# A change to a kernel

A Trainium2 kernel in raw Bass. Each change is traced through the code before it is run; then its result is given, and at the end why.

## The inputs

From the reference program:

~~~python
kernel_name = 'mk_adaln_attn_ffn_d1_seqx_r8_9083c5'
~~~

The reference program's inputs, by name, type and shape:

~~~text
x: float32 [64, 32, 128]
cond_1024: float32 [64, 128]
mask_Bx1x1xS_ff0: float32 [64, 1, 1, 32]
L0_cond_c_attn_w: float32 [128, 384]
L0_cond_c_attn_b: float32 [384]
L0_cond_c_proj_w: float32 [128, 128]
L0_cond_c_proj_b: float32 [128]
L0_cond_uk_w: float32 [128, 128]
L0_cond_uk_b: float32 [128]
L0_cond_uv_w: float32 [128, 128]
L0_cond_uv_b: float32 [128]
L0_attn_q_proj_w: float32 [128, 128]
L0_attn_k_proj_w: float32 [128, 128]
L0_attn_v_proj_w: float32 [128, 128]
L0_attn_b_proj_w: float32 [4, 128]
L0_attn_q_conv_w: float32 [128, 4]
L0_attn_k_conv_w: float32 [128, 4]
L0_attn_v_conv_w: float32 [128, 4]
L0_attn_fir_short_w: float32 [4, 32, 7]
L0_attn_fir_long_w: float32 [4, 32, 31]
L0_attn_alpha: float32 [4, 1]
L0_attn_gmix_w1: float32 [256, 128]
L0_attn_gmix_b1: float32 [256]
L0_attn_gmix_w2: float32 [16, 256]
L0_attn_gmix_b2: float32 [16]
L0_attn_o_norm_w: float32 [32]
L0_attn_o_proj_w: float32 [128, 128]
L0_cond2_WQ_w: float32 [128, 1024]
L0_cond2_WQ_b: float32 [1024]
L0_cond2_WK_w: float32 [128, 1024]
L0_cond2_WK_b: float32 [1024]
L0_cond2_WV_w: float32 [128, 1024]
L0_cond2_WV_b: float32 [1024]
L0_cond2_WO_w: float32 [1024, 128]
L0_cond2_WO_b: float32 [128]
L0_ffn_router_w: float32 [8, 128]
L0_ffn_router_b: float32 [8]
L0_ffn_fc1_w: float32 [8, 512, 128]
L0_ffn_fc1_b: float32 [8, 512]
L0_ffn_fc2_w: float32 [8, 128, 512]
L0_ffn_fc2_b: float32 [8, 128]
L0_ffn_layer_scale: float32 [8, 128]
~~~

## The kernel

This version passes the check below. Parts that the changes do not touch are left out, as marked.

~~~python
import numpy as np
import concourse.bass as bass
from concourse import mybir
from contextlib import ExitStack
NB, L, D = 64, 32, 128
N = NB * L
P = 128
T = N // P
J = P // L
CH = 4
NC = N // CH
H1, D1 = 16, 8
# ... lines 13 to 16 left out
C3 = H3 * D3 // P
K3 = L + 2
E, HID = 8, 512
HC = HID // P
CAP = int(1.2 * (N // E + 1))
SLOTS = E * CAP
TH, NH = T // 2, N // 2
AREA_A = 15200
AREA = AREA_A + 19744
XROWS = SLOTS + 2 * N
SP = -(-SLOTS // P)
YROWS = 3 * N + SLOTS
PADW = L + 3
NEG = -1e30
# ... lines 31 to 37 stand in the diff
           ("bpT", H2), ("gw1T", 2 * D), ("gw2T", 2 * H1), ("opT", D), ("wq3", C3 * P), ("wk3", C3 * P),
           ("wv3", C3 * P), ("wo3", C3 * P), ("rwT", E),
           ("cwq", 4), ("cwk", 4), ("cwv", 4),
           ("firs", 7), ("firl", 31), ("gb1", 2), ("onw", 1), ("bq3", C3), ("bk3", C3), ("bv3", C3), ("bo3", 1),
           ("fb1", E * HC), ("fb2", E), ("lsc", E),
           ("gb2r", H1), ("alphar", 4), ("rbr", E)]
def offsets(fields):
    at, out = 0, {}
    for name, width in fields:
        out[name] = (at, width)
        at += width
    return out, at
def program(nc, xT, w, cst, mask, fc1, fc2, xscr, yscr, nscr, vscr, uscr, zscr, out):
    fp32, i32 = mybir.dt.float32, mybir.dt.int32
    ALU, ACT, AX = mybir.AluOpType, mybir.ActivationFunctionType, mybir.AxisListType
# ... lines 53 to 55 left out
    with ctx:
# ... lines 57 to 62 left out
        XT = sb("XT", N)
        hT = sb("hT", N)
# ... lines 65 to 71 left out
        PS = ctx.enter_context(nc.psum_tensor("PS", [P, 8, 512], fp32))
# ... lines 73 to 75 left out
        def cs(name, a=0, b=None):
            o, n = co[name]
            return Cn[:, o + a:o + (n if b is None else b)]
# ... lines 79 to 81 left out
        def small(n):
            a = small_at[0]
            small_at[0] += n
            return SM[:, a:a + n]
        ident = cs("ident")
        def br(at, n):
            return AR[:, AREA_A + at:AREA_A + at + n]
        def bank(i, cols=512, at=0):
            return PS[:, i, at:at + cols]
# ... lines 91 to 105 left out
        mx1 = small(2 * H1).rearrange("p (r h) -> p r h", r=2)
        sm1 = small(H1)
        rs1 = small(H1)
# ... lines 109 to 131 left out
        beta, nk, nq, cf1, cf2 = (small(TH * H2).rearrange("p (h t) -> p h t", h=H2) for _ in range(5))
        gate, mu, sd, bmx = (small(TH * 16).rearrange("p (t r h) -> p t r h", t=TH, r=4) for _ in range(4))
        lmx, oms = (small(TH * 4).rearrange("p (t h) -> p t h", t=TH) for _ in range(2))
# ... lines 135 to 141 left out
        PTc = ar(6848, 512)
        PTd = ar(7360, 1024).rearrange("p (h i q) -> p h i q", h=H3, i=2)
        aT3 = ar(8384, 1024).rearrange("p (c n) -> p c n", c=C3)
        Pie3 = ar(9408, 64).rearrange("p (j h) -> p j h", j=J)
        PiT3 = AR[0:64, 9472:9600]
        YT = ar(9600, 128)
        EZ = ar(12304, SP * (D + 1)).rearrange("p (a c) -> p a c", a=SP)
        Y = ar(10240, T * (D + 1)).rearrange("p (t c) -> p t c", t=T)
        FW = br(0, 8192).rearrange("p (e s n) -> p e s n", e=E, s=2)
        mx3, sm3, rs3 = small(H3), small(H3), small(H3)
        LG = small(T * E).rearrange("p (t e) -> p t e", t=T)
        lm = small(T)
        OH = small(2 * T * E).rearrange("p (s t e) -> p s t e", s=2, t=T)
        tq = small(T * E).rearrange("p (t e) -> p t e", t=T)
# ... lines 156 to 164 stand in the diff
        XGT = ar(776, 2 * CAP).rearrange("p (r n) -> p r n", r=2)
        GH = ar(776 + 2 * CAP, 2 * HC * CAP).rearrange("p (r m n) -> p r m n", r=2, m=HC)
        YE = ar(776 + 10 * CAP, 2 * CAP).rearrange("p (r n) -> p r n", r=2)
        YO = ar(776 + 12 * CAP, 768).rearrange("p (r s c) -> p r s c", r=2, s=3)
# ... lines 169 to 174 stand in the diff
        s_img, s_imgsb = sem("img_ps"), sem("img_sb")
        s_qp, s_kp, s_qsw, s_ksw = sem("q_ps"), sem("k_ps"), sem("q_swz"), sem("k_swz")
        s_zero, s_k00 = sem("zeroed"), sem("k_img_slot")
        s_vie, s_z1p, s_z1 = sem("vie"), sem("z1_ps"), sem("z1_sb")
        s_ak, s_ak3, s_z2p, s_z2s, s_z2d, s_z2 = sem("ak_ps"), sem("ak_sb"), sem("z2_ps"), sem("z2_sb"), sem("z2_dram"), sem("z2_in")
        s_mk = sem("mask_sum")
        a_kx, a_s, a_s1, a_mx, a_s3, a_p, a_pn, a_xr = (sem(f"a_{n}") for n in ("kx", "s", "s1", "mx", "s3", "p", "pn", "xr"))
        a_pie, a_t, a_pt, a_v, a_vt, a_vx, a_pv, a_at, a_h, a_hs = (
            sem(f"a_{n}") for n in ("pie", "t", "pt", "v", "vt", "vx", "pv", "at", "h", "hs"))
        ch_v, ch_a = sem("dve_chain"), sem("act_chain")
        b_full, b_free = [sem(f"b_full{i}") for i in range(2)], [sem(f"b_free{i}") for i in range(2)]
        (b_pad, b_cv, b_silu, b_qm, b_qa, b_sq, b_coef, b_vb, b_gsc, b_vd, b_u0, b_nd, b_pn, b_solved, b_ud,
         b_fm, b_fa, b_fl, b_st, b_dev, b_dd, b_ddsq, b_dsq, b_std, b_stds, b_ee, b_exp, b_wts, b_mixp, b_mix, b_osq, b_ors, b_on,
         b_utm) = (sem(f"b_{n}") for n in (
             "pad cv silu qm qa sq coef vb gsc vd u0 nd pn solved ud fm fa fl st dev dd ddsq dsq std stds ee exp wts "
             "mixp mix osq ors on utm").split())
        (c_q, c_qs, c_k, c_ks, c_kx, c_t, c_ts, c_s, c_s1, c_mx, c_s3, c_p, c_pn, c_ptc, c_pie, c_ptd, c_pit, c_pits, c_pv, c_at,
         c_y, c_ys, c_yt, c_ytm, c_lg, c_zero) = (sem(f"c_{n}") for n in (
             "q qs k ks kx t ts s s1 mx s3 p pn ptc pie ptd pit pits pv at y ys yt ytm lg zero").split())
        (d_ex, d_exps, d_oh, d_cum, d_slot, d_sc, d_xt, d_xts, d_f1, d_f1s, d_f2, d_ye, d_yt, d_yts, d_x1t, d_x1s, d_out, d_fin,
         d_xz, d_fw, d_zt, d_yz, d_di) = (sem(f"d_{n}") for n in (
             "ex exps oh cum slot sc xt xts f1 f1s f2 ye yt yts x1t x1s out fin xz fw zt yz di").split())
# ... lines 197 to 205 left out
        def use(half, name, n=0):
            i = USES.index((half, name, n))
            return 6 + i % 2, b_full[i % 2], b_free[i % 2], i // 2 + 1
        def await_full(eng, *u):
            b, full, _, n = use(*u)
            eng.wait_ge(full, n)
            return b
        def await_freed(eng, *u):
            _, _, free, n = use(*u)
# ... lines 215 to 218 left out
        def _(sp):
# ... lines 220 to 257 left out
            sp.dma_start(xscr[0:full, :].rearrange("(a p) c -> p a c", p=P), EZ[:, 0:full // P, :]).then_inc(d_xz, 16)
            sp.dma_start(xscr[full:SLOTS, :], EZ[0:SLOTS - full, full // P, :]).then_inc(d_xz, 16)
            for a in range(0, 2 * N, 4 * P):
                sp.dma_start(yscr[a:a + 4 * P, :].rearrange("(a p) c -> p a c", p=P), EZ[:, 0:4, 0:D]).then_inc(d_yz, 16)
            sp.wait_ge(d_sc, 16 * 2 * T)
            for e in range(E):
                if e >= 2:
                    sp.wait_ge(d_di, e - 1)
                for s, (a, b) in enumerate(RPARTS):
                    sp.dma_start(XG[0:b - a, e % 2, s, :], xscr[e * CAP + a:e * CAP + b, :]).then_inc(d_xg[e % 2], 16)
            for r in range(2):
                sp.wait_ge(d_yd[r], 16 * 3 * E // 2)
            for c in range(CH):
                for s in range(2):
                    sp.dma_start(YG[:, s, 4 * c:4 * c + 4, :], yscr[s * N + c * NC:s * N + (c + 1) * NC, :].rearrange("(t p) c -> p t c", p=P)).then_inc(d_ga[c], 16)
# ... lines 273 to 277 left out
        def _(pool):
# ... lines 279 to 286 left out
            pool.tensor_tensor(vie, vimg[:, :].rearrange("p (b o) -> p b o", o=1).broadcast_to([P, NB, H1]),
                               cs("hm16").rearrange("p (o h) -> p o h", o=1).broadcast_to([P, NB, H1]), ALU.mult).then_inc(s_vie, 1)
            pool.wait_ge(s_am, 16 * J)
            pool.tensor_tensor(Mk[:, :, :], Mk[:, :, :], cs("nonc").rearrange("p (o k) -> p o k", o=1).broadcast_to([P, T, K1]), ALU.add).then_inc(s_mk, 1)
            hm4 = cs("hm4").rearrange("p (o h u) -> p o h u", o=1, u=1).broadcast_to([P, G1, 4, K1])
# ... lines 292 to 304 left out
            def shift(t):
                pool.wait_ge(a_mx, t + 1)
                pool.tensor_tensor(S2[:, t % 2], S2[:, t % 2], mx1[:, t % 2].rearrange("p (h o) -> p h o", o=1).broadcast_to([P, H1, K1]),
                                   ALU.subtract).then_inc(a_s3, 1)
            def values(t):
# ... lines 310 to 312 left out
                pool.tensor_tensor(Vx1[:, t % 2], Vt1, cs("hmv").rearrange("p (o c) -> p o c", o=1).broadcast_to([P, J, P]),
# ... lines 314 to 347 left out
            def deviations(half):
                pool.wait_ge(b_st, half + 1)
                for t in range(TH):
                    pool.tensor_tensor(DV[:, t].rearrange("p r (h c) -> p (r h) c", h=H2), BR[:, t, 0:3].rearrange("p r h c -> p (r h) c"),
                                       mu[:, t, 0:3].rearrange("p r (h o) -> p (r h) o", o=1).broadcast_to([P, 12, D2]), ALU.subtract).then_inc(b_dev, 1)
# ... lines 353 to 358 left out
            def zero3():
                pool.wait_ge(a_h, T)
                pool.wait_ge(a_s, T)
                pool.memset(kx3, 0.0).then_inc(c_zero, 1)
                pool.memset(EZ[:, :, 0:D], 0.0).then_inc(d_zt, 1)
                pool.tensor_copy(EZ[:, :, D], cs("empty")).then_inc(d_zt, 1)
                pool.tensor_copy(Y[:, :, D], cs("tok")).then_inc(c_zero, 1)
            def shift3(t):
                pool.wait_ge(c_mx, t + 1)
                pool.tensor_tensor(Sc, Sc, mx3.rearrange("p (h o) -> p h o", o=1).broadcast_to([P, H3, K3]), ALU.subtract).then_inc(c_s3, 1)
            def diag3(t):
                pool.wait_ge(c_ptc, t + 1)
                if t >= 1:
                    pool.wait_ge(c_pv, t)
                pool.tensor_tensor(PTd, PTc.rearrange("p (h o q) -> p h o q", h=H3, o=1).broadcast_to([P, H3, 2, L]),
                                   cs("jm2").rearrange("p (o i u) -> p o i u", o=1, u=1).broadcast_to([P, H3, 2, L]), ALU.mult).then_inc(c_ptd, 1)
            def tile3(t, pieces=()):
                if t >= 1:
                    diag3(t - 1)
                if t < T:
# ... lines 379 to 384 stand in the diff
                      (lambda h: short_sum(h, 5, 7),), (), (), (deviations,))
            for piece in PIECES[0]:
                piece(0)
            for i in range(1, TH):
                tile1(TH + 1 + i, PIECES[i])
            mix(0)
            zero3()
            for t in range(TH):
                tile3(t, PIECES[t])
# ... lines 394 to 407 stand in the diff
                pool.wait_ge(d_yts, e + 1)
                for s, (a, b) in enumerate(RPARTS):
                    pool.indirect_dma_start(out=yscr, out_offset=bass.IndirectOffsetOnAxis(ap=gI[0:b - a, 3 * e + s:3 * e + s + 1], axis=0),
                                            in_=YO[0:b - a, e % 2, s, :], in_offset=None).then_inc(d_yd[e % 2], 16)
        @block.tensor
        def _(pe):
            mm = pe.matmul
            def q_proj(n):
                pe.wait_ge(s_x[n], 16)
                mm(bank(n if n < 2 else 6), wt("wqkv", 0, D), XT[:, n * NC:(n + 1) * NC], start=True, stop=True).then_inc(s_qp, 1)
            def k_proj(n):
                mm(bank(2 + n if n < 2 else 7), wt("wqkv", D, 2 * D), XT[:, n * NC:(n + 1) * NC], start=True, stop=True).then_inc(s_kp, 1)
            pe.wait_ge(s_w, 16)
            mm(bank(4, NB), wt("ukT"), wt("condT"), start=True, stop=True)
            mm(bank(4, NB, NB), wt("uvT"), wt("condT"), start=True, stop=True).then_inc(s_img, 1)
# ... lines 423 to 426 left out
            for t in range(T):
                if t % 4 == 0 and t >= 8:
                    pe.wait_ge(s_z1, t // 4 - 1)
                ins = mm(PS[0:64, 6 + (t // 4) % 2, (t % 4) * P:(t % 4 + 1) * P], vie[:, J * t:J * t + J, :], wt("cproj"), start=True, stop=True)
                if t % 4 == 3:
                    ins.then_inc(s_z1p, 1)
            def image_values():
                pe.wait_ge(s_wb, 16)
                pe.wait_ge(s_z1, 4)
                for i, name in enumerate(("wk3", "wv3")):
                    for c in range(C3):
                        ins = mm(bank(6 + i, NB, NB * c), wt(name, c * P, (c + 1) * P), wt("condT"), start=True, stop=True)
                ins.then_inc(s_ak, 1)
            def image_output(r):
# ... lines 441 to 443 left out
                for i in range(8):
                    h = 8 * r + i
                    o = 64 * (h % 2)
                    ins = mm(PS[0:64, 6 + (h % 2), (i // 2) * P:(i // 2 + 1) * P], av3[o:o + 64, (h // 2) * NB:(h // 2 + 1) * NB],
                             wt("wo3", (h // 2) * P, (h // 2 + 1) * P)[o:o + 64], start=True, stop=True)
                ins.then_inc(s_z2p, 1)
            def scores(t):
# ... lines 451 to 456 left out
                for g in range(G1):
                    ins = mm(PS[:, g // 2, (g % 2) * 132:(g % 2 + 1) * 132], Qd[:, g, (t % TH) * P:(t % TH + 1) * P],
                             Kx[:, t % 2, g].rearrange("p h k -> p (h k)"), start=True, stop=True)
                ins.then_inc(a_s, 1)
            def v_rows(t):
# ... lines 462 to 466 left out
                for j in range(J):
                    ins = mm(PS[:, 3, j * P:(j + 1) * P], Xr[:, j].rearrange("p o n -> p (o n)"),
# ... lines 469 to 479 left out
            def weigh(t):
# ... lines 481 to 484 left out
                for j in range(J):
                    for g in range(G1):
                        ins = mm(PS[32 * g:32 * g + 32, 5, 32 * j:32 * j + 32], Vx1[:, t % 2, j, 32 * g:32 * g + 32],
                                 PT1[:, t % 2, g, 32 * j:32 * j + 32], start=True, stop=True)
                ins.then_inc(a_pv, 1)
            def project(t):
                pe.wait_ge(a_at, t + 1)
                mm(PS[:, 4, P:2 * P], Z1[:, t, :], PiT1[0:64, t % 2], start=True, stop=False)
                mm(PS[:, 4, P:2 * P], wt("cproj"), aT1[:, t % 2], start=False, stop=True).then_inc(a_h, 1)
# ... lines 494 to 513 left out
            def take(half, name, n=0):
                b, _, free, count = use(half, name, n)
                if count > 1:
                    pe.wait_ge(free, count - 1)
# ... lines 518 to 520 left out
            def proj(half):
# ... lines 522 to 524 left out
                for i, name in ((2, "v"), (1, "k"), (0, "q")):
                    for c in range(2):
# ... lines 527 to 529 left out
                        filled(mm(bank(b), wt(name + "pT"), hT[:, n * NC:(n + 1) * NC], start=True, stop=True), half, name, c)
            def v_turn(half):
# ... lines 532 to 539 left out
                for t in range(TH):
                    n = TH * half + t
                    ins = mm(bank(b, H2, H2 * t), hT[:, n * P:(n + 1) * P], wt("bpT"), start=True, stop=True)
                filled(ins, half, "beta")
            def norms(half):
                for i, name in ((1, "nk"), (0, "nq")):
                    pe.wait_ge(b_sq, 2 * half + 2 - i)
                    b = take(half, name)
                    for t in range(TH):
                        ins = mm(bank(b, H2, H2 * t), sqr[i][:, t * P:(t + 1) * P], cs("hm2"), start=True, stop=True)
                    filled(ins, half, name)
            def gram(half, name, lhs, rhs):
                for h in range(H2):
                    b = take(half, name, h)
                    for t in range(TH):
                        for f in range(2):
                            c0 = t * P + 64 * f
                            ins = mm(PS[64 * f:64 * f + 64, b, 64 * t:64 * t + 64], lhs[32 * h:32 * h + 32, c0:c0 + 64],
                                     rhs[32 * h:32 * h + 32, c0:c0 + 64], start=True, stop=True)
# ... lines 559 to 564 left out
            def gates(half):
                for n in range(4):
                    m, c = n // 2, n % 2
                    b = take(half, "g1", n)
                    filled(mm(bank(b), wt("gw1T", m * P, (m + 1) * P), hT[:, (2 * half + c) * NC:(2 * half + c + 1) * NC], start=True, stop=True), half, "g1", n)
# ... lines 570 to 572 left out
                for t in range(TH):
                    for m in range(2):
                        ins = mm(bank(b, H1, H1 * t), g1T[:, m, t * P:(t + 1) * P], wt("gw2T", m * H1, (m + 1) * H1), start=(m == 0), stop=(m == 1))
# ... lines 576 to 585 left out
            def read_out(half):
                pe.wait_ge(b_utm, 16 * (half + 1))
                for n in range(4):
                    c, f = n // 2, n % 2
                    b = take(half, "o", n)
                    for i in range(4):
                        for h in range(H2):
                            ins = mm(PS[64 * f:64 * f + 64, b, i * P + 32 * h:i * P + 32 * h + 32], GA[64 * f:64 * f + 64, h, 4 * c + i, :],
                                     UT[64 * f:64 * f + 64, h, 4 * c + i, :], start=True, stop=True)
                    filled(ins, half, "o", n)
            def out_proj(half):
# ... lines 597 to 602 left out
                for c in range(2):
                    await_freed(pe, half, "ot", c)
                    b = take(half, "op", c)
                    filled(mm(bank(b), wt("opT"), OT[:, c * NC:(c + 1) * NC], start=True, stop=True), half, "op", c)
            def proj3(t, name, done):
                x = XT[:, t * P:(t + 1) * P]
                for c in range(C3):
                    if name == "wk3" and c % 4 == 0:
                        pe.wait_ge(c_qs, 2 * t + 1 + c // 4)
                    ins = mm(PS[:, c // 4, (c % 4) * P:(c % 4 + 1) * P], wt(name, c * P, (c + 1) * P), x, start=True, stop=True)
# ... lines 613 to 619 left out
            def weigh3(t):
# ... lines 621 to 623 left out
                if t >= 1:
                    pe.wait_ge(c_ytm, t)
                    pe.wait_ge(c_lg, t)
                for f in range(2):
                    for h in range(H3):
                        o = 64 * (h % 2)
                        ins = mm(PS[o:o + 64, 4 + f, (h // 2) * 64:(h // 2 + 1) * 64], kt3[64 * f:64 * f + 64, 64 * h:64 * h + 64],
# ... lines 631 to 637 left out
            def scores3(t):
# ... lines 639 to 641 left out
                for j in range(J):
                    for c in range(C3):
                        ins = mm(PS[32 * j:32 * j + 32, 2 + c // 4, (c % 4) * 68:(c % 4 + 1) * 68], qs[:, c, 32 * j:32 * j + 32],
                                 kx3[:, c, j].rearrange("p h k -> p (h k)"), start=True, stop=True)
                ins.then_inc(c_s, 1)
            def output3(t):
                pe.wait_ge(c_at, 2 * t + 2)
                mm(bank(4, P), Z2[:, t * P:(t + 1) * P], PiT3, start=True, stop=False)
                for c in range(C3):
                    ins = mm(bank(4, P), wt("wo3", c * P, (c + 1) * P), aT3[:, c, :], start=False, stop=(c == C3 - 1))
                ins.then_inc(c_y, 1)
            def turn3(t):
                pe.wait_ge(c_ys, t + 1)
                pe.transpose(bank(5, P), YT, ident)
                mm(bank(5, E, P), YT, wt("rwT"), start=True, stop=True).then_inc(c_yt, 1)
# ... lines 657 to 676 left out
            for t in range(TH):
                tile1(t)
                if t in (1, 3):
                    image_output(t // 2)
            PIECES = ((proj,), (v_turn,), (norms,), (couplings,), (readings,), (gates, filters_turn), (), (read_out,))
            for t in range(TH, TH + 2):
                tile1(t)
            for piece in PIECES[0]:
                piece(0)
            for i in range(1, TH):
                tile1(TH + 1 + i, PIECES[i])
            tile1(T + 1)
            out_proj(0)
            pe.wait_ge(s_z2, 16)
# ... lines 691 to 702 stand in the diff
                for i in range(4):
# ... lines 704 to 710 stand in the diff
                if e:
                    pe.wait_ge(d_xts, e)
                for s, (a, b) in enumerate(RPARTS):
                    ins = pe.transpose(bank(0, b - a, a), XG[0:b - a, e % 2, s, 0:D], cs("ident")[0:b - a, 0:b - a])
                ins.then_inc(d_xt, 1)
            def hidden(e):
                pe.wait_ge(d_xts, e + 1)
                for m in range(HC):
                    if e:
                        pe.wait_ge(d_f1s, HC * (e - 1) + m + 1)
                    mm(bank(1 + m, CAP), FW[:, e, 0, m * P:(m + 1) * P], XGT[:, e % 2], start=True, stop=True).then_inc(d_f1, 1)
            def result(e):
                if e:
                    pe.wait_ge(d_ye, e)
                for m in range(HC):
                    pe.wait_ge(d_f1s, HC * e + m + 1)
                    ins = mm(bank(5, CAP), FW[:, e, 1, m * P:(m + 1) * P], GH[:, e % 2, m], start=(m == 0), stop=(m == HC - 1))
                ins.then_inc(d_f2, 1)
            def rows_out(e):
# ... lines 730 to 732 left out
                for s, (a, b) in enumerate(RPARTS):
# ... lines 734 to 736 left out
            for e in range(E):
                hidden(e)
                if e < E - 1:
# ... lines 740 to 743 left out
            rows_out(E - 1)
        @block.scalar
        def _(act):
# ... lines 747 to 761 left out
            def softexp(t):
# ... lines 763 to 765 left out
                A(P1[:, t % 2].rearrange("p h k -> p (h k)"), S2[:, t % 2].rearrange("p h k -> p (h k)"), ACT.Exp).then_inc(a_p, 1)
# ... lines 767 to 855 left out
            def gate_exp(half):
                act.wait_ge(b_ee, half + 1)
                A(gate, gate, ACT.Exp).then_inc(b_exp, 1)
# ... lines 859 to 873 left out
            def softexp3(t):
# ... lines 875 to 877 left out
                A(P3.rearrange("p h k -> p (h k)"), Sc.rearrange("p h k -> p (h k)"), ACT.Exp).then_inc(c_p, 1)
# ... lines 879 to 889 left out
            def out3(t):
# ... lines 891 to 893 left out
                A(Y[:, t, 0:D], bank(5, P), ACT.Copy).then_inc(c_ytm, 1)
            def tile3(t, pieces=()):
                if t < T:
                    if t == 0:
                        act.wait_ge(c_zero, 1)
# ... lines 899 to 936 left out
                      (lambda h: short_taps(h, 5, 7),), (gelus, rows_out), (), (variances,))
            for t in range(TH, TH + 2):
                tile1(t)
            for piece in PIECES[0]:
                piece(0)
            for i in range(1, TH):
                tile1(TH + 1 + i, PIECES[i])
            tile1(T + 1)
            for rest in (delta_variance, gate_exp, finish):
                rest(0)
            for t in range(TH):
                tile3(t, PIECES[t])
            for rest in (delta_variance, gate_exp, finish):
# ... lines 950 to 957 stand in the diff
                    A(GH[:, e % 2, m], bank(1 + m, CAP), ACT.Gelu, bias=wt("fb1", e * HC + m, e * HC + m + 1)).then_inc(d_f1s, 1)
        @block.vector
        def _(dve):
            chain = [0]
            def link(ins):
                chain[0] += 1
                ins.then_inc(ch_v, 1)
                dve.wait_ge(ch_v, chain[0])
            def q_swizzle(n):
                dve.wait_ge(s_qp, n + 1)
                qps = bank(n if n < 2 else 6).rearrange("p (t j n) -> p t j n", j=J, n=L)
                s = n % 2
                if n >= 2:
# ... lines 971 to 982 left out
            def mask1(t):
                dve.wait_ge(a_s, t + 1)
                for i in range(2):
                    dve.scalar_tensor_tensor(out=S2[:, t % 2, 8 * i:8 * i + 8, :], in0=PS[:, i, 0:264].rearrange("p (h k) -> p h k", h=8),
                                             scalar=float(1.0 / np.sqrt(np.float32(D1))),
                                             in1=cs("c01").rearrange("p (o k) -> p o k", o=1).broadcast_to([P, 8, K1]),
# ... lines 989 to 991 left out
                dve.tensor_reduce(mx1[:, t % 2], S2[:, t % 2], AX.X, ALU.max).then_inc(a_mx, 1)
# ... lines 993 to 998 left out
            def norm1(t):
                dve.wait_ge(a_p, t + 1)
                link(dve.tensor_reduce(sm1, P1[:, t % 2], AX.X, ALU.add))
                link(dve.reciprocal(rs1, sm1))
# ... lines 1003 to 1007 left out
                dve.tensor_tensor(Pie1[:, t % 2], sm1.rearrange("p (o h) -> p o h", o=1).broadcast_to([P, J, H1]),
                                  cs("jm4").rearrange("p (j o) -> p j o", o=1).broadcast_to([P, J, H1]), ALU.mult).then_inc(a_pie, 1)
# ... lines 1010 to 1034 left out
            def coefficients(half):
                for name in ("beta", "nk", "nq"):
                    await_freed(dve, half, name)
                dve.reciprocal(nq, nq)
                link(dve.reciprocal(nk, nk))
                link(dve.tensor_tensor(cf1, beta, nk, ALU.mult))
                dve.tensor_tensor(cf2, cf1, nk, ALU.mult).then_inc(b_coef, 1)
            def couple(half, name, lag=None):
                G, m = (GN, "maskn") if name == "gn" else (GA, "maska")
                for h in range(H2):
                    b = await_full(dve, half, name, h)
                    freed(dve.tensor_tensor(G[:, h], bank(b).rearrange("p (t n) -> p t n", n=64),
                                            cs(m).rearrange("p (o n) -> p o n", o=1).broadcast_to([P, TH, 64]), ALU.mult), half, name, h)
# ... lines 1048 to 1078 left out
            def stats(half):
# ... lines 1080 to 1082 left out
                for g in range(2):
                    t = slice(4 * g, 4 * g + 4)
                    x = BR[:, t, 0:3].rearrange("p t r h c -> p t (r h) c")
                    dve.tensor_reduce(bmx[:, t, 0:3].rearrange("p t r h -> p t (r h)"), x, AX.X, ALU.max)
                    link(dve.tensor_reduce(mu[:, t, 0:3].rearrange("p t r h -> p t (r h)"), x, AX.X, ALU.add))
                dve.tensor_scalar(mu[:, :, 0:3], mu[:, :, 0:3], 1.0 / D2, None, ALU.mult).then_inc(b_st, 1)
            def spreads(half):
                dve.wait_ge(b_dsq, TH * (half + 1))
                for g in range(2):
                    t = slice(4 * g, 4 * g + 4)
                    dve.tensor_reduce(sd[:, t, 0:3].rearrange("p t r h -> p t (r h)"), DV[:, t].rearrange("p t r (h c) -> p t (r h) c", h=H2), AX.X, ALU.add)
            def delta_stats(half):
                for n in range(4):
                    c, f = n // 2, n % 2
                    b = await_full(dve, half, "o", n)
                    o = slice(64 * f, 64 * f + 64)
# ... lines 1099 to 1102 left out
                for g in range(2):
                    t = slice(4 * g, 4 * g + 4)
                    link(dve.tensor_reduce(mu[:, t, 3], BR[:, t, 3], AX.X, ALU.add))
                    link(dve.tensor_scalar(mu[:, t, 3], mu[:, t, 3], 1.0 / D2, None, ALU.mult))
                    dve.tensor_tensor(DD[:, t], BR[:, t, 3], mu[:, t, 3].rearrange("p t (h o) -> p t h o", o=1).broadcast_to([P, 4, H2, D2]),
                                      ALU.subtract).then_inc(b_dd, 1)
                link(dve.tensor_reduce(bmx[:, :, 3], BR[:, :, 3], AX.X, ALU.max))
            def mixture(half):
                for g in range(2):
                    dve.wait_ge(b_ddsq, 2 * half + g + 1)
                    ins = dve.tensor_reduce(sd[:, 4 * g:4 * g + 4, 3], DD[:, 4 * g:4 * g + 4], AX.X, ALU.add)
# ... lines 1114 to 1121 left out
                link(dve.tensor_reduce(lmx, gate.rearrange("p t r h -> p t h r"), AX.X, ALU.max))
                bc = lambda x: x.rearrange("p t (o h) -> p t o h", o=1).broadcast_to([P, TH, 4, H2])
                dve.tensor_tensor(gate, gate, bc(lmx), ALU.subtract).then_inc(b_ee, 1)
            def mixed(half):
                bc = lambda x: x.rearrange("p t (o h) -> p t o h", o=1).broadcast_to([P, TH, 4, H2])
                dve.wait_ge(b_exp, half + 1)
                link(dve.tensor_reduce(lmx, gate.rearrange("p t r h -> p t h r"), AX.X, ALU.add))
                link(dve.reciprocal(lmx, lmx))
                dve.tensor_tensor(gate, gate, bc(lmx), ALU.mult).then_inc(b_wts, 1)
                dve.wait_ge(b_wts, half + 1)
                for r in (1, 2, 3):
                    for g in range(2):
                        t = slice(4 * g, 4 * g + 4)
# ... lines 1135 to 1140 left out
            def normalise(half):
                dve.wait_ge(b_osq, half + 1)
                link(dve.tensor_reduce(oms, OS, AX.X, ALU.add))
                dve.tensor_scalar(oms, oms, 1.0 / D2, 1e-5, ALU.mult, ALU.add).then_inc(b_ors, 1)
                dve.wait_ge(b_ors, 2 * half + 2)
                link(dve.reciprocal(oms, oms))
# ... lines 1147 to 1154 left out
            def keys3(t):
                dve.wait_ge(c_ks, 2 * t + 2)
                if t == 0:
                    dve.wait_ge(c_zero, 1)
                else:
                    dve.wait_ge(c_s, t)
                for f in range(2):
                    o = slice(64 * f, 64 * f + 64)
# ... lines 1163 to 1165 left out
            def mask3(t):
# ... lines 1167 to 1169 left out
                for i in range(2):
                    dve.scalar_tensor_tensor(out=Sc[:, 8 * i:8 * i + 8, :], in0=PS[:, 2 + i, 0:272].rearrange("p (h k) -> p h k", h=8), scalar=1.0 / 8.0,
                                             in1=cs("band").rearrange("p (o k) -> p o k", o=1).broadcast_to([P, 8, K3]), op0=ALU.mult, op1=ALU.add).then_inc(c_s1, 1)
                dve.wait_ge(c_s1, 2 * t + 2)
                dve.tensor_reduce(mx3, Sc, AX.X, ALU.max).then_inc(c_mx, 1)
            def norm3(t):
                dve.wait_ge(c_p, t + 1)
                link(dve.tensor_reduce(sm3, P3, AX.X, ALU.add))
                link(dve.reciprocal(rs3, sm3))
# ... lines 1179 to 1183 left out
                dve.tensor_tensor(Pie3, sm3.rearrange("p (o h) -> p o h", o=1).broadcast_to([P, J, H3]),
                                  cs("jm4").rearrange("p (j o) -> p j o", o=1).broadcast_to([P, J, H3]), ALU.mult).then_inc(c_pie, 1)
# ... lines 1186 to 1189 left out
            def logits3(t):
                dve.wait_ge(c_ytm, t + 1)
                dve.tensor_tensor(LG[:, t], bank(5, E, P), wt("rbr"), ALU.add).then_inc(c_lg, 1)
# ... lines 1193 to 1219 left out
            PIECES = {3: (coefficients, lambda h: couple(h, "gn", 20),), 4: (lambda h: couple(h, "ga"),), 7: (stats, gate_in, delta_stats, spreads)}
            BETWEEN = (lambda h: convolve(h, 2, "v"), lambda h: long_filter(h, 0, 5), lambda h: long_filter(h, 10, 15),
                       lambda h: long_filter(h, 28, 31), lambda h: solve(h, 0, 3), lambda h: solve(h, 6, 10), lambda h: solve(h, 15, 21), lambda h: None)
            INSIDE = (None, lambda h: convolve(h, 1, "k"), lambda h: long_filter(h, 5, 10), lambda h: long_filter(h, 15, 20), None,
                      lambda h: solve(h, 3, 6), lambda h: solve(h, 10, 15), lambda h: solve(h, 21, L - 1))
            BETWEEN[0](0)
            for i in range(1, TH):
                tile1(TH + 1 + i, PIECES.get(i, ()), INSIDE[i])
                BETWEEN[i](0)
            for rest in (mixture, mixed, normalise, residual):
                rest(0)
            zero_pads(1)
            for t in range(TH):
                tile3(t, PIECES.get(t, ()), INSIDE[t])
# ... lines 1234 to 1286 stand in the diff
            def rows_in(e):
                dve.wait_ge(d_xt, e + 1)
                if e >= 2:
# ... lines 1290 to 1296 stand in the diff
                dve.tensor_copy(gI[:, 3 * e:3 * e + 3], g).then_inc(d_di, 1)
            def result(e):
                dve.wait_ge(d_f2, e + 1)
                link(dve.tensor_scalar(YE[:, e % 2], bank(5, CAP), wt("fb2", e, e + 1), wt("lsc", e, e + 1), ALU.add, ALU.mult))
                dve.tensor_tensor(YE[:, e % 2], YE[:, e % 2], XGT[:, e % 2], ALU.add).then_inc(d_ye, 1)
            def rows_out(e):
                dve.wait_ge(d_yt, e + 1)
                if e >= 2:
                    dve.wait_ge(d_yd[e % 2], 16 * 3 * (e // 2))
                for s, (a, b) in enumerate(RPARTS):
                    ins = dve.tensor_copy(YO[0:b - a, e % 2, s, :], PS[0:b - a, 6, s * P:(s + 1) * P])
                ins.then_inc(d_yts, 1)
            rows_in(0)
            for e in range(E):
                if e < E - 1:
# ... lines 1312 to 1315 left out
            rows_out(E - 1)
            for t in range(T):
                dve.wait_ge(d_ga[t // 4], 16 * 2)
                link(dve.tensor_scalar(RO[:, t, :], YG[:, 0, t, :], tv[:, 0, t:t + 1], None, ALU.mult))
                link(dve.scalar_tensor_tensor(out=RO[:, t, :], in0=YG[:, 1, t, :], scalar=tv[:, 1, t:t + 1], in1=RO[:, t, :], op0=ALU.mult, op1=ALU.add))
                dve.tensor_tensor(RO[:, t, :], RO[:, t, :], X1[:, t, :], ALU.add).then_inc(d_fin, 1)
def constants():
    p = np.arange(P)
    j, q = p // L, p % L
    f = np.float32
    c = {}
    c["ident"] = np.eye(P)
    c["hm2"] = p[:, None] // D2 == np.arange(H2)[None]
    c["ones"] = np.ones((P, P))
    c["before"] = (p[:, None] < p[None])
    c["hm4"] = (p[:, None] % 32) // D1 == np.arange(4)[None]
    c["hmv"] = (p[:, None] // L == (p[None] % 32) // D1)
    c["hm16"] = p[:, None] // D1 == np.arange(H1)[None]
    c["jm4"] = j[:, None] == np.arange(J)[None]
    c["c01"] = np.arange(K1)[None] <= q[:, None] + 1
    c["nonc"] = -10000.0 * (1 - c["c01"])
    k64 = np.arange(64)
    same = (j[:, None] % 2) == (k64[None] // L)
    c["maskn"] = -1.0 * (same & (k64[None] % L < q[:, None]))
    c["maska"] = 1.0 * (same & (q[:, None] <= k64[None] % L))
    band = np.full((P, K3), NEG)
    band[:, 0] = 0
    band[:, 1:L + 1][np.abs(np.arange(L)[None] - q[:, None]) <= 1] = 0
    band[(q == 0) | (q == L - 1), L + 1] = 0
    c["band"] = band
    c["jm2"] = (j[:, None] % 2) == np.arange(2)[None]
# ... lines 1347 to 1353 stand in the diff
    return np.concatenate([c[n].astype(f) for n, _ in CONSTS], axis=1)
def kernel(**inputs):
    import concourse.bacc as bacc
    from concourse.bass_utils import run_bass_kernel_spmd
    i = {k: np.asarray(v) for k, v in inputs.items()}
    col = lambda a: a.reshape(-1, P).T
    row = lambda a: np.broadcast_to(a.reshape(1, -1), (P, a.size))
    order = lambda a: a.reshape(4, H2, -1)[[0, 1, 3, 2]].reshape(a.shape)
    A, G, S, F = "L0_cond_", "L0_attn_", "L0_cond2_", "L0_ffn_"
    w = {
        "wqkv": i[A + "c_attn_w"], "cproj": i[A + "c_proj_w"], "ukT": i[A + "uk_w"].T, "uvT": i[A + "uv_w"].T,
        "condT": i["cond_1024"].T, "qpT": i[G + "q_proj_w"].T, "kpT": i[G + "k_proj_w"].T, "vpT": i[G + "v_proj_w"].T,
        "bpT": i[G + "b_proj_w"].T, "gw1T": i[G + "gmix_w1"].T,
        "gw2T": order(i[G + "gmix_w2"]).T.reshape(2, P, H1).transpose(1, 0, 2).reshape(P, -1), "opT": i[G + "o_proj_w"].T,
# ... lines 1368 to 1372 left out
        "onw": np.tile(i[G + "o_norm_w"], H2).reshape(P, 1), "bq3": col(i[S + "WQ_b"]), "bk3": col(i[S + "WK_b"]), "bv3": col(i[S + "WV_b"]),
# ... lines 1374 to 1378 left out
    arrays = {
        "xT": np.ascontiguousarray(i["x"].reshape(N, D).T),
        "w": np.ascontiguousarray(np.concatenate([w[n] for n, _ in WEIGHTS], axis=1)),
        "cst": constants(),
        "mask": np.ascontiguousarray(i["mask_Bx1x1xS_ff0"].reshape(NB, L)),
        "fc1": np.ascontiguousarray(i[F + "fc1_w"].transpose(2, 0, 1)),
        "fc2": np.ascontiguousarray(i[F + "fc2_w"].transpose(2, 0, 1).reshape(HC, P, E, D).transpose(1, 2, 0, 3).reshape(P, E, HID)),
# ... lines 1386 to 1389 left out
    scratch = {"xscr": (XROWS, D + 1), "yscr": (YROWS, D), "nscr": (2, P, 1024), "vscr": (2, P, 1024), "uscr": (2, P, 1024), "zscr": (NB, H3, D)}
    aps += [nc.dram_tensor(k, s, f, kind="Internal").ap() for k, s in scratch.items()]
    o = nc.dram_tensor("out", (N, D), f, kind="ExternalOutput").ap()
# ... lines 1393 to 1395 left out
~~~

## The check

Each version is built for the chip and then run in the instruction-level simulator with its race detector on. The run must end, and the outputs must be finite and agree with the reference within bounds. A version can fail by a data race, a semaphore race, a deadlock, NaN or inf, wrong values, a read of memory that it has not written, or a refusal by the build. The simulator fills memory that was never written with NaN and refuses most reads of bytes that still belong to an earlier tile.

## Change 1, to the kernel above

~~~diff
--- before.py
+++ after.py
@@ -31,7 +31,7 @@
 EPS = 1e-9
 CONSTS = [("ident", P), ("hm2", H2), ("ones", P), ("before", P), ("hm4", G1), ("hmv", P), ("hm16", H1),
           ("jm4", J), ("c01", K1), ("nonc", K1), ("maskn", 64), ("maska", 64), ("band", K3), ("jm2", 2),
-          ("rank", E), ("ebase", E), ("dummy", 2 * T), ("seg", E * 2 * T), ("tok", T), ("empty", SP), ("slotix", 3)]
+          ("rank", E), ("ebase", E), ("dummy", 2 * T), ("seg8", E * 8), ("seg4", E * 4), ("seg16", E * T), ("tok", T), ("empty", SP), ("slotix", 3)]
 WEIGHTS = [("wqkv", 3 * D), ("cproj", D), ("ukT", D), ("uvT", D), ("condT", NB),
            ("bq1", 1), ("bk1", 1), ("ukb", 1), ("uvb", 1), ("cpb", 1), ("bv1r", D),
            ("qpT", D), ("kpT", D), ("vpT", D),
@@ -156,9 +156,8 @@
         tv = small(2 * T).rearrange("p (s t) -> p s t", s=2)
         tk = small(2 * T).rearrange("p (s t) -> p s t", s=2)
         vl = small(2 * T).rearrange("p (s t) -> p s t", s=2)
-        tot = small(2 * T * E)
-        run_ = small(2 * T * E)
-        pos = small(2 * T * E).rearrange("p (s t e) -> p s t e", s=2, t=T)
+        tot, run_, pos_ = (small(T * E) for _ in range(3))
+        carry, add = small(E), small(E)
         pown, keep, slot, sidx, gidx = (small(2 * T) for _ in range(5))
         sI, gI = (small(2 * T).bitcast(i32) for _ in range(2))
         XG = ar(0, 6 * (D + 1)).rearrange("p (r s c) -> p r s c", r=2, s=3)
@@ -169,6 +168,7 @@
         X1 = br(8192, N).rearrange("p (t c) -> p t c", t=T)
         YG = br(10240, 2 * N).rearrange("p (s t c) -> p s t c", s=2, t=T)
         RO = br(14336, N).rearrange("p (t c) -> p t c", t=T)
+        ROUTES = [(0, 8), (8, 12), (12, 16)]
         RPARTS = [(0, P), (P, 2 * P), (2 * P, CAP)]
         s_w, s_wb, s_c, s_am = sem("weights_in"), sem("more_weights_in"), sem("consts_in"), sem("mask_in")
         s_x = [sem(f"x{c}_in") for c in range(CH)]
@@ -379,6 +379,10 @@
                     shift3(t)
                 for piece in pieces:
                     piece(1)
+            def scatter(s, a, b):
+                for t in range(a, b):
+                    pool.indirect_dma_start(out=xscr, out_offset=bass.IndirectOffsetOnAxis(ap=sI[:, s * T + t:s * T + t + 1], axis=0),
+                                            in_=Y[:, t, :], in_offset=None).then_inc(d_sc, 16)
             for t in range(TH + 2):
                 tile1(t)
             PIECES = ((), (q_sum,), (lambda h: short_sum(h, 1, 3),), (v_scaled, couplings, lambda h: short_sum(h, 3, 5)),
@@ -394,14 +398,19 @@
             mix(1)
             for t in range(TH, T + 1):
                 tile3(t)
-            pool.wait_ge(d_slot, 1)
-            pool.wait_ge(d_xz, 16 * 2)
-            pool.wait_ge(c_zero, 2)
+                for k, (a, b) in enumerate(ROUTES[:2]):
+                    if t == b + 3:
+                        if k == 0:
+                            pool.wait_ge(d_xz, 16 * 2)
+                            pool.wait_ge(c_zero, 2)
+                        pool.wait_ge(d_slot, k + 1)
+                        pool.wait_ge(c_ytm, b)
+                        scatter(0, a, b)
             pool.wait_ge(c_ytm, T)
-            for s in range(2):
-                for t in range(T):
-                    pool.indirect_dma_start(out=xscr, out_offset=bass.IndirectOffsetOnAxis(ap=sI[:, s * T + t:s * T + t + 1], axis=0),
-                                            in_=Y[:, t, :], in_offset=None).then_inc(d_sc, 16)
+            pool.wait_ge(d_slot, 3)
+            scatter(0, *ROUTES[2])
+            pool.wait_ge(d_slot, 4)
+            scatter(1, 0, T)
             pool.wait_ge(d_yz, 16 * 8)
             for e in range(E):
                 pool.wait_ge(d_di, e + 1)
@@ -691,12 +700,19 @@
             for t in range(TH):
                 tile3(t, PIECES[t])
             out_proj(1)
+            def count(k, s, a, b):
+                pe.wait_ge(d_oh, k + 1)
+                ohf = OH[:, s, a:b].rearrange("p t e -> p (t e)")
+                c0 = 256 * s + a * E
+                mm(bank(6, (b - a) * E, c0), cs("before"), ohf, start=True, stop=True)
+                mm(bank(6, (b - a) * E, c0 + T * E), cs("ones"), ohf, start=True, stop=True).then_inc(d_cum, 1)
             for t in range(TH, T + 1):
                 tile3(t)
-            pe.wait_ge(d_oh, 1)
-            ohf = OH[:, :, :, :].rearrange("p s t e -> p (s t e)")
-            mm(bank(1, 2 * T * E), cs("before"), ohf, start=True, stop=True)
-            mm(bank(2, 2 * T * E), cs("ones"), ohf, start=True, stop=True).then_inc(d_cum, 1)
+                for k, (a, b) in enumerate(ROUTES[:2]):
+                    if t == b + 2:
+                        count(k, 0, a, b)
+            count(2, 0, *ROUTES[2])
+            count(2, 1, 0, T)
             for c in range(CH):
                 if c >= 1:
                     pe.wait_ge(d_x1s, c)
@@ -704,7 +720,7 @@
                     t = 4 * c + i
                     ins = pe.transpose(bank(7, P, i * P), XT[:, t * P:(t + 1) * P], ident)
                 ins.then_inc(d_x1t, 1)
-            pe.wait_ge(d_slot, 1)
+            pe.wait_ge(d_slot, 4)
             pe.wait_ge(d_fw, 32)
             def rows_in(e):
                 pe.wait_ge(d_xg[e % 2], 16 * 3 * (e // 2 + 1))
@@ -950,8 +966,10 @@
                 rest(1)
             for t in range(TH, T + 1):
                 tile3(t)
-            act.wait_ge(d_ex, 1)
-            A(LG, LG, ACT.Exp).then_inc(d_exps, 1)
+                for k, (a, b) in enumerate(ROUTES):
+                    if t == min(b + 1, T):
+                        act.wait_ge(d_ex, k + 1)
+                        A(LG[:, a:b], LG[:, a:b], ACT.Exp).then_inc(d_exps, 1)
             for e in range(E):
                 for m in range(HC):
                     act.wait_ge(d_f1, HC * e + m + 1)
@@ -1234,53 +1252,79 @@
                 BETWEEN[t](1)
             for rest in (mixture, mixed, normalise, residual):
                 rest(1)
+            def probabilities(a, b):
+                link(dve.tensor_reduce(lm[:, a:b], LG[:, a:b], AX.X, ALU.max))
+                dve.tensor_tensor(LG[:, a:b], LG[:, a:b], by_expert(lm, a, b), ALU.subtract).then_inc(d_ex, 1)
+            def by_expert(x, a, b):
+                return x[:, a:b].rearrange("p (t o) -> p t o", o=1).broadcast_to([P, b - a, E])
+            def picks(k, a, b):
+                rk = cs("rank").rearrange("p (o e) -> p o e", o=1).broadcast_to([P, b - a, E])
+                l, q, m = LG[:, a:b], tq[:, a:b], lm[:, a:b]
+                dve.wait_ge(d_exps, k + 1)
+                link(dve.tensor_reduce(m, l, AX.X, ALU.add))
+                link(dve.reciprocal(m, m))
+                link(dve.tensor_tensor(l, l, by_expert(lm, a, b), ALU.mult))
+                for s in range(2):
+                    link(dve.tensor_reduce(tv[:, s, a:b], l, AX.X, ALU.max))
+                    link(dve.tensor_tensor(q, l, by_expert(tv[:, s], a, b), ALU.is_equal))
+                    link(dve.tensor_tensor(q, q, rk, ALU.mult))
+                    link(dve.tensor_reduce(tk[:, s, a:b], q, AX.X, ALU.max))
+                    link(dve.tensor_tensor(OH[:, s, a:b], rk, by_expert(tk[:, s], a, b), ALU.is_equal))
+                    if s == 0:
+                        link(dve.scalar_tensor_tensor(out=l, in0=OH[:, 0, a:b], scalar=-4.0, in1=l, op0=ALU.mult, op1=ALU.add))
+                link(dve.tensor_tensor(m, tv[:, 0, a:b], tv[:, 1, a:b], ALU.add))
+                link(dve.tensor_scalar(m, m, EPS, None, ALU.add))
+                link(dve.reciprocal(m, m))
+                link(dve.tensor_tensor(tv[:, :, a:b], tv[:, :, a:b], m.rearrange("p (o t) -> p o t", o=1).broadcast_to([P, 2, b - a]), ALU.mult))
+                link(dve.tensor_scalar(vl[:, :, a:b], tv[:, :, a:b], EPS, None, ALU.is_gt))
+                for s in range(2):
+                    ins = dve.tensor_tensor(OH[:, s, a:b], OH[:, s, a:b], by_expert(vl[:, s], a, b), ALU.mult)
+                ins.then_inc(d_oh, 1)
+            def place(k, s, a, b):
+                n = b - a
+                c0 = 256 * s + a * E
+                dve.wait_ge(d_cum, k + 1)
+                tt, rn, ps = (x[:, 0:E * n] for x in (tot, run_, pos_))
+                pt = ps.rearrange("p (t e) -> p t e", e=E)
+                link(dve.tensor_copy(tt.rearrange("p (e t) -> p e t", e=E), bank(6, n * E, c0 + T * E).rearrange("p (t e) -> p e t", e=E)))
+                link(dve.tensor_tensor_scan(out=rn, data0=cs(f"seg{n}"), data1=tt, initial=0.0, op0=ALU.mult, op1=ALU.add))
+                link(dve.tensor_tensor(rn, rn, tt, ALU.subtract))
+                link(dve.tensor_tensor(pt, rn.rearrange("p (e t) -> p t e", e=E), bank(6, n * E, c0).rearrange("p (t e) -> p t e", e=E), ALU.add))
+                link(dve.tensor_tensor(pt, pt, carry.rearrange("p (o e) -> p o e", o=1).broadcast_to([P, n, E]), ALU.add))
+                if s == 0:
+                    link(dve.tensor_reduce(add, tt.rearrange("p (e t) -> p e t", e=E), AX.X, ALU.add))
+                    dve.tensor_tensor(carry, carry, add, ALU.add)
+                u = slice(s * T + a, s * T + b)
+                link(dve.tensor_tensor(pt, pt, OH[:, s, a:b], ALU.mult))
+                link(dve.tensor_reduce(pown[:, u], pt, AX.X, ALU.add))
+                link(dve.tensor_tensor(pt, OH[:, s, a:b], cs("ebase").rearrange("p (o e) -> p o e", o=1).broadcast_to([P, n, E]), ALU.mult))
+                link(dve.tensor_reduce(slot[:, u], pt, AX.X, ALU.add))
+                link(dve.tensor_scalar(keep[:, u], pown[:, u], float(CAP), None, ALU.is_lt))
+                link(dve.tensor_tensor(keep[:, u], keep[:, u], vl[:, s, a:b], ALU.mult))
+                link(dve.tensor_tensor(slot[:, u], slot[:, u], pown[:, u], ALU.add))
+                link(dve.tensor_tensor(slot[:, u], slot[:, u], keep[:, u], ALU.mult))
+                link(dve.tensor_scalar(pown[:, u], keep[:, u], -1.0, 1.0, ALU.mult, ALU.add))
+                link(dve.tensor_tensor(sidx[:, u], pown[:, u], cs("dummy", s * T + a, s * T + b), ALU.mult))
+                link(dve.tensor_tensor(sidx[:, u], sidx[:, u], slot[:, u], ALU.add))
+                dve.tensor_copy(sI[:, u], sidx[:, u]).then_inc(d_slot, 1)
+                link(dve.tensor_tensor(tv[:, s, a:b], tv[:, s, a:b], keep[:, u], ALU.mult))
+            link(dve.memset(carry, 0.0))
             for t in range(TH, T + 1):
                 tile3(t)
+                for k, (a, b) in enumerate(ROUTES[:2]):
+                    if t == b:
+                        dve.wait_ge(c_lg, b)
+                        probabilities(a, b)
+                    if t == b + 1:
+                        picks(k, a, b)
+                    if t == b + 3:
+                        place(k, 0, a, b)
+            a, b = ROUTES[2]
             dve.wait_ge(c_lg, T)
-            eb = lambda x: x.rearrange("p (t o) -> p t o", o=1).broadcast_to([P, T, E])
-            rk = cs("rank").rearrange("p (o e) -> p o e", o=1).broadcast_to([P, T, E])
-            link(dve.tensor_reduce(lm, LG, AX.X, ALU.max))
-            dve.tensor_tensor(LG, LG, eb(lm), ALU.subtract).then_inc(d_ex, 1)
-            dve.wait_ge(d_exps, 1)
-            link(dve.tensor_reduce(lm, LG, AX.X, ALU.add))
-            link(dve.reciprocal(lm, lm))
-            link(dve.tensor_tensor(LG, LG, eb(lm), ALU.mult))
-            for s in range(2):
-                link(dve.tensor_reduce(tv[:, s], LG, AX.X, ALU.max))
-                link(dve.tensor_tensor(tq, LG, eb(tv[:, s]), ALU.is_equal))
-                link(dve.tensor_tensor(tq, tq, rk, ALU.mult))
-                link(dve.tensor_reduce(tk[:, s], tq, AX.X, ALU.max))
-                link(dve.tensor_tensor(OH[:, s], rk, eb(tk[:, s]), ALU.is_equal))
-                if s == 0:
-                    link(dve.scalar_tensor_tensor(out=LG, in0=OH[:, 0], scalar=-4.0, in1=LG, op0=ALU.mult, op1=ALU.add))
-            link(dve.tensor_tensor(lm, tv[:, 0], tv[:, 1], ALU.add))
-            link(dve.tensor_scalar(lm, lm, EPS, None, ALU.add))
-            link(dve.reciprocal(lm, lm))
-            link(dve.tensor_tensor(tv, tv, lm.rearrange("p (o t) -> p o t", o=1).broadcast_to([P, 2, T]), ALU.mult))
-            link(dve.tensor_scalar(vl, tv, EPS, None, ALU.is_gt))
-            dve.tensor_tensor(OH, OH, vl.rearrange("p s (t o) -> p s t o", o=1).broadcast_to([P, 2, T, E]), ALU.mult).then_inc(d_oh, 1)
-            dve.wait_ge(d_cum, 1)
-            totv = tot.rearrange("p (e s t) -> p e s t", e=E, s=2)
-            ohe = OH[:, :, :, :].rearrange("p s t e -> p e s t")
-            link(dve.tensor_copy(totv, bank(2, 2 * T * E).rearrange("p (s t e) -> p e s t", s=2, t=T)))
-            link(dve.tensor_tensor_scan(out=run_, data0=cs("seg"), data1=tot, initial=0.0, op0=ALU.mult, op1=ALU.add))
-            link(dve.tensor_tensor(run_, run_, tot, ALU.subtract))
-            link(dve.tensor_tensor(pos, run_.rearrange("p (e s t) -> p s t e", e=E, s=2), bank(1, 2 * T * E).rearrange("p (s t e) -> p s t e", s=2, t=T), ALU.add))
-            st = lambda x: x.rearrange("p (s t) -> p s t", s=2)
-            link(dve.tensor_tensor(pos, pos, OH, ALU.mult))
-            link(dve.tensor_reduce(st(pown), pos, AX.X, ALU.add))
-            eb4 = cs("ebase").rearrange("p (o u e) -> p o u e", o=1, u=1).broadcast_to([P, 2, T, E])
-            link(dve.tensor_tensor(pos, OH, eb4, ALU.mult))
-            link(dve.tensor_reduce(st(slot), pos, AX.X, ALU.add))
-            link(dve.tensor_scalar(keep, pown, float(CAP), None, ALU.is_lt))
-            link(dve.tensor_tensor(st(keep), st(keep), vl, ALU.mult))
-            link(dve.tensor_tensor(slot, slot, pown, ALU.add))
-            link(dve.tensor_tensor(tv, tv, st(keep), ALU.mult))
-            link(dve.tensor_tensor(slot, slot, keep, ALU.mult))
-            link(dve.tensor_scalar(pown, keep, -1.0, 1.0, ALU.mult, ALU.add))
-            link(dve.tensor_tensor(sidx, pown, cs("dummy"), ALU.mult))
-            link(dve.tensor_tensor(sidx, sidx, slot, ALU.add))
-            dve.tensor_copy(sI, sidx).then_inc(d_slot, 1)
+            probabilities(a, b)
+            picks(2, a, b)
+            place(2, 0, a, b)
+            place(3, 1, 0, T)
             for c in range(CH):
                 dve.wait_ge(d_x1t, c + 1)
                 dve.tensor_copy(X1[:, 4 * c:4 * c + 4, :].rearrange("p t c -> p (t c)"), bank(7)).then_inc(d_x1s, 1)
@@ -1290,7 +1334,7 @@
                     dve.wait_ge(d_ye, e - 1)
                 dve.tensor_copy(XGT[:, e % 2], bank(0, CAP)).then_inc(d_xts, 1)
                 g = gidx[:, 3 * e:3 * e + 3]
-                link(dve.tensor_scalar(g, cs("slotix"), run_[:, e * 2 * T + T:e * 2 * T + T + 1], float(N), ALU.is_ge, ALU.mult))
+                link(dve.tensor_scalar(g, cs("slotix"), carry[:, e:e + 1], float(N), ALU.is_ge, ALU.mult))
                 for s, (a, b) in enumerate(RPARTS):
                     ins = dve.tensor_tensor(g[0:b - a, s:s + 1], g[0:b - a, s:s + 1], XG[0:b - a, e % 2, s, D:D + 1], ALU.add)
                 link(ins)
@@ -1347,7 +1391,8 @@
     c["rank"] = np.broadcast_to(E - np.arange(E), (P, E))
     c["ebase"] = np.broadcast_to(CAP * np.arange(E), (P, E))
     c["dummy"] = SLOTS + P * np.arange(2 * T)[None] + p[:, None]
-    c["seg"] = np.broadcast_to(np.arange(E * 2 * T) % (2 * T) != 0, (P, E * 2 * T))
+    for n in (8, 4, 16):
+        c[f"seg{n}"] = np.broadcast_to(np.arange(E * n) % n != 0, (P, E * n))
     c["tok"] = P * np.arange(T)[None] + p[:, None]
     c["empty"] = 2 * N + P * np.arange(SP)[None] + p[:, None]
     c["slotix"] = P * np.arange(3)[None] + p[:, None]
~~~

### Trace

Step 1. Hunks in order.
- CONSTS: `seg` (256 wide) becomes `seg8`, `seg4`, `seg16` (64 + 32 + 128 = 224).
- Buffers: `tot`, `run_`, `pos` (3 × 256) become three of T*E = 128, plus `carry` and `add` of 8 each.
- `ROUTES` = (0,8), (8,12), (12,16).
- Pool: `scatter(s, a, b)` is issued inside the tile3 loop at t = 11 and 15, the rest after it; waits on d_slot 1..4, c_ytm, d_xz, c_zero.
- PE: `count` writes bank 6 (formerly banks 1 and 2), waits on d_oh, increments d_cum; the later wait becomes d_slot ≥ 4.
- ACT: Exp by slices of LG; waits on d_ex, increments d_exps.
- DVE: `probabilities`, `picks`, `place` by route; `carry` replaces `run_` in `rows_in`.
- `constants()`: the three seg masks.

Step 2. Space and shapes. The small buffers fall from 768 to 400 columns and the constants by 32, so space shrinks. `cs(f"seg{n}")` needs n = 8, 4, 4, 16, and all three names exist with width E*n. In `constants()`, `np.arange(E * n) % n != 0` resets the scan at each expert. Bank 6 columns, with `c0 = 256 * s + a * E`:
- route 0: 0–63 and 128–191
- route 1: 64–95 and 192–223
- route 2: 96–127 and 224–255
- second picks: 256–383 and 384–511

The total is 512 fp32, exactly one bank, and no matmul exceeds it.

Step 3. Could the new waits form a cycle? For route 0:
- DVE after tile3(8) subtracts and sets d_ex = 1.
- ACT after tile3(9) (min(9,16)) sets d_exps = 1.
- DVE after tile3(9) runs `picks`, giving d_oh = 1.
- PE after tile3(10) counts, giving d_cum = 1.
- DVE after tile3(11) places, giving d_slot = 1.
- Pool after tile3(11) scatters.

Each wait is for work placed at the same or an earlier t. Route 1 is the same at 12, 13, 13, 14, 15, 15. Route 2: ACT's Exp at t = 16, the rest after the loops. `dve.wait_ge(c_lg, b)` needs DVE's own logits3(7) before the end of tile3(8). The tile3 body on DVE is left out, but the loop runs to t = T and the old code waited c_lg ≥ T right after it, which fits a lag of one tile. No cycle shows in the printed lines.

Step 4. Values. The old scan ran over (s, t) for each expert: all first picks, then all second picks. The new order is place(0), place(1), place(2) with s = 0, then place(3, 1, 0, T), with `carry` growing only for s == 0. So carry is 0, then the totals of tiles 0–7, of 0–11, of 0–15. The exclusive prefix `rn - tt` plus `carry` gives the old position. `run_[e*2T+T]` was the exclusive sum at the first s = 1 tile, that is, the total of all first picks; `carry[:, e:e+1]` is the same number. The order of picks agrees.

Step 5. Is `carry` ordered on DVE? `dve.tensor_tensor(carry, carry, add, ALU.add)` has no link, but its input `add` is linked, the read of carry before it is linked, and several linked instructions follow before the next `place`. The Trainium skill's PSUM page states that VectorE's queue is strict FIFO, and its VectorE page notes that even one intervening op removes the stale read. `link(dve.memset(carry, 0.0))` precedes the first read. This suspicion closes.

Step 6. Slices shared across engines. ACT's Exp touches LG[:, 0:8] while DVE's logits write tile 8 and up: disjoint. `OH` slices for route k+1 are disjoint from those that PE reads for route k; count(2, 1) reads OH[:, 1, 0:16] after d_oh = 3, when DVE no longer writes OH. `sI[:, u]` is written before its d_slot step, and a scatter reads only published columns. Scatter reads of Y wait for c_ytm ≥ b, and `d_xz` ≥ 32 and `c_zero` ≥ 2 come before the first scatter. d_sc still totals 16 × 2T = 512, which SP awaits.

Step 7. Bank 6 against earlier users. `use` returns 6 + i % 2, so bank 6 served the half-1 pieces, the last being `out_proj(1)`. DVE's `residual(1)` stands before the loop, and d_oh = 1 comes from DVE after it, so the first count is behind that reader, insofar as residual is the reader (its body is left out). The printed tile3 matmuls use banks 0 to 5. Later, `rows_out` reuses bank 6, after `pe.wait_ge(d_slot, 4)`, which follows the reads of place(3).

Step 8. Bank 6 between routes: can PE write it while DVE reads it?
- Route 0 to 1: count(1) waits d_oh ≥ 2. `picks(1)` at DVE t = 13 follows `place(0)` at t = 11, whose two bank reads are linked. Ordered.
- Route 1 to 2: count(2, 0) waits d_oh ≥ 3, from `picks(2)` after the loop; `place(1)` at t = 15 is earlier. Ordered.

Step 9. The last pair: `count(2, 0, *ROUTES[2])` then `count(2, 1, 0, T)`. Both wait d_oh ≥ k + 1 = 3. The first ends with d_cum = 3. The second finds its wait already met and at once issues two 128-column fp32 matmuls into bank 6, columns 256–383 and 384–511, ending with d_cum = 4.

DVE meanwhile is at `place(2, 0, 12, 16)`, where `dve.wait_ge(d_cum, k + 1)` is d_cum ≥ 3. That is met when count(2, 0) finishes, not count(2, 1). It then reads `bank(6, n * E, c0 + T * E)`, columns 224–255, and three linked ops later columns 96–127.

Is there any wait that puts PE's second count after those reads, or those reads after it? PE has none between the two counts, and DVE first waits for d_cum ≥ 4 in place(3). So all 128 partitions of bank 6 are written by TensorE and read by VectorE without order.

Step 10. Do disjoint columns save it? The skill's PSUM page says that a different address in the same bank and quadrant still collides, raises `PSUM_COLLISION` and can return wrong data; its rule is to guard by bank × quadrant, not by address. Kernel code elsewhere respects this: `logits3` waits on c_ytm, so its read of bank 5 follows ACT's read of other columns there. The overlap is also near in time: the d_cum = 3 increment releases the DVE read just as the next matmul starts.

Step 11. Remaining places. The X1 transposes use bank 7, which place does not touch. XG transposes to bank 0 and hidden's banks 1–4 come after d_slot = 4. d_cum, d_oh and d_slot each have one incrementing engine, in order, so no ambiguous wait arises.

Step 12. Weighing. Routing order, sums, shapes and waits hold in the printed lines. The one fault is the unordered TensorE write and VectorE read of bank 6 in the last route, present on every schedule since no wait separates them. The expected result is a reported PSUM bank conflict. The remaining doubt is whether the detector judges by bank rather than by bytes.

Verdict before the run: it fails with a data race (chance of passing: 9 in 100).

### Result

The version failed with a data race.

~~~text
PsumBankConflict: PSUM bank conflict (core 0): DVE READ(PS) and the earlier PE WRITE(PS) both use PSUM bank 6, partitions 0-31, and nothing orders them: the earlier instruction is PE instruction #2714 and engine DVE is only synchronized with PE instructions through #2712.
Prior Instruction I-4021 :  PE Matmult out=[dt.float32@PS_set+3456:[[4096, 128], [1, 128]]] in=[dt.float32@SM_set+1120:[[2464, 128], [1, 128]], dt.float32@Cn_set+132:[[1081, 128], [1, 128]]] start_tensor_calc=True stop_tensor_calc=True tile_size=(128, 128) tile_position=(0, 0)  update:S[d_cum]++1
Current Instruction I-7151 : DVE TensorCopy wait:S[d_cum]>=3 out=[dt.float32@SM_set+1472:[[2464, 128], [1, 32]]] in=[dt.float32@PS_set+3296:[[4096, 128], [1, 8], [8, 4]]]  update:S[dve_chain]++1
~~~

## Trying a fix

Step 9 found it: PE #2714 (I-4021) is the `ones` matmul of `count(2, 1, 0, T)`, and I-7151, the first bank 6 read of `place(2, 0, a, b)`, waits only for d_cum>=3. A wait for 4 is missing; other printed routes are ordered.

~~~diff
--- before.py
+++ after.py
@@ -1324,4 +1324,5 @@
             probabilities(a, b)
             picks(2, a, b)
+            dve.wait_ge(d_cum, 4)
             place(2, 0, a, b)
             place(3, 1, 0, T)
~~~

With d_cum at 4, both counts of the last route have completed before `place(2, 0, a, b)` reads bank 6, and PE writes that bank again only after d_slot reaches 4. No cycle arises: `count(2, 1, 0, T)` waits only for d_oh at 3, which `picks(2, a, b)` has already supplied. The wait for 3 inside `place` becomes redundant. The remaining risk is a later fault that the first message hid, or a reader in a left-out line. Chance of passing: 90 in 100.

The patched version passed the check.

The run confirms that waiting for `d_cum` at 4 before `place(2, 0, a, b)` clears the conflict and that no further fault showed on the checked run; the patched version was not run on a chip. The patch cures the fault. It gives up the overlap of the second picks' count with the route 2 placement. The waits inside the last two `place` calls are now already met. The printed lines show no other place to mend.

## Why change 1 failed

The deciding rule is stated by the message and by the Trainium skill's PSUM page: two engines have to be ordered by bank and quadrant, not by address. Disjoint columns of bank 6 therefore give no protection.

A chip is exposed too: that page reports error 1004 and wrong read data when such accesses overlap (not run here).

In the kernel before the change, one `d_cum` increment came after both matmuls, ahead of every read.

The trace in hindsight. Steps 9 and 10 decided it, and both hold: the missing wait, and the rule that disjoint columns do not help. The result settles the doubt of step 12: the detector judges by bank. Step 7 on `residual(1)` and step 3 on the tile bodies rested on left-out lines; the patched version still counts every route in bank 6, and no fault was reported there. The trace named no second fault, and the run showed none.

To carry over. When one batch of matmuls is split into several with their own semaphore steps, check whether the step that releases the first reader lets TensorE go on writing other columns of the same PSUM bank in a 32-partition quadrant that the reader also uses; disjoint columns do not separate the two engines.
